# A change to a kernel

A Trainium2 kernel in raw Bass. Each change is traced through the code before it is run; then its result is given, and at the end why.

## The inputs

From the reference program:

~~~python
kernel_name = 'mk_gnn_ffn_d1_gnn_r16_9a5b85'
~~~

The reference program's inputs, by name, type and shape:

~~~text
x: float32 [3125, 256]
src: int32 [103125]
dst: int32 [103125]
L0_gnn_W_in: float32 [256, 256]
L0_gnn_b_in: float32 [256]
L0_gnn_W_out: float32 [256, 256]
L0_gnn_b_out: float32 [256]
L0_ffn_gamma: float32 [256]
L0_ffn_beta: float32 [256]
L0_ffn_Wr: float32 [256, 8]
L0_ffn_br: float32 [8]
L0_ffn_W1: float32 [8, 256, 512]
L0_ffn_b1: float32 [8, 512]
L0_ffn_W2: float32 [8, 512, 256]
L0_ffn_b2: float32 [8, 256]
~~~

## The kernel

This version passes the check below. Parts that the changes do not touch are left out, as marked.

~~~python
from contextlib import ExitStack
import concourse.bass as bass
from concourse import mybir
F32 = mybir.dt.float32
F16 = mybir.dt.float16
I32 = mybir.dt.int32
I16 = mybir.dt.int16
ALU = mybir.AluOpType
ACT = mybir.ActivationFunctionType
AX = mybir.AxisListType
ROUND = 1.5 * 2.0**23
def gnn_ffn(nc, x, src, dst, edges, W_inT, b_in, W_outT, b_out, gamma, beta, Wr, br, W1, b1, W2, b2, out):
    N, D = x.shape
    E = src.shape[0]
    NP = 125
    T = N // NP
# ... lines 17 to 32 left out
    assert N < 2**15 and EC % GRAN == 0
    assert N == NP * T and E % (GRAN * NP) == 0 and (E - SLOTS) % GRAN == 0
    NE, _, H = W1.shape
    HK = H // 128
    TOP = 2
    WP = H // 128
# ... lines 39 to 49 stand in the diff
    EARLY_AT = 2
    XR = 4
    LAG = 3
    HX = 25
    HX_EVERY = 2
    assert N % HX == 0 and T + 1 + HX * HX_EVERY <= 3 * T + 1
    assert FT % FR == 0 and FU < FA - 8
# ... lines 57 to 76 left out
    with ExitStack() as ctx:
# ... lines 78 to 82 left out
        REG = 3126
        adj = sb("adj", [128, T * REG], F16)
        v_a = sb("v_a", [128, T * 2 * D], F16)
        v_b = sb("v_b", [128, T * 2 * D], F16)
        ps = ctx.enter_context(nc.psum_tensor("ps", [128, 8, 512], F32))
        def over(buf, at, n, dt, parts=128):
            size = 4 if dt in (F32, I32) else 2
            assert at % size == 0
            v = buf[0:parts, at // 2:at // 2 + n * size // 2]
            return v if dt == F16 else v.bitcast(dt)
        def of_tile(flat, i, u, at, n):
            dt, size = flat.dtype, 2 if flat.dtype == F16 else 4
            tiles = flat.bitcast(mybir.dt.uint8).rearrange("p (i u b) -> p i u b", i=T // WIN, u=WIN)
# ... lines 96 to 113 left out
        at = (T - WIN) * T * NP * 2
        x_flat = over(adj, at, T * D, F32, NP)
        x_all = x_flat.rearrange("p (t f) -> p t f", t=T)
        at = 0
        def take(n, dt, parts=128):
            nonlocal at
            v = over(adj, at, n, dt, parts)
            at += (n * (4 if dt in (F32, I32) else 2) + 3) // 4 * 4
            return v
# ... lines 123 to 125 left out
        at = (WIN * T * NP * 2 + 3) // 4 * 4
# ... lines 127 to 129 left out
        at = digits_at
# ... lines 131 to 137 left out
        at = end
# ... lines 139 to 171 left out
        at = 0
# ... lines 173 to 183 left out
        XW = 2 * D
# ... lines 185 to 204 left out
        def taker(buf):
            used = [0]
            def take(n, dt, parts=128):
                v = over(buf, used[0], n, dt, parts)
                used[0] += (n * (4 if dt in (F32, I32) else 2) + 3) // 4 * 4
                assert used[0] <= (T * REG * 2 if buf is adj else T * 2 * D * 2), used
                return v
            return take
# ... lines 213 to 219 stand in the diff
        lg = fa(T * NE, F32, NP).rearrange("p (t e) -> p t e", t=T)
        stats2 = fa(6, F32, NP)
        mv_t = fa(2, F32, NP)
        mv2 = fa(2 * T, F32, NP).rearrange("p (t s) -> p t s", s=2)
        ve2, sd2, rt2 = (fa(WIN, F32, NP) for _ in range(3))
        ve3, sd3, rt3 = (fa(1, F32, NP) for _ in range(3))
        rr = fa(T, F32, NP)
        gb_max = fa(2, F32)
        gb_sq = fa(2, F32)
        xn_sq = fa(2, F32)
        xs_scale = fa(2, F32)
        pow_i = fa(NE, I32)
        pow_j = fa(NE, I32)
# ... lines 233 to 239 stand in the diff
        w_top1, w_top2 = fa(T, F32, NP), fa(T, F32, NP)
# ... lines 241 to 247 stand in the diff
        xs_f = fa(WIN * 2 * D, F16)
        xs_r = [xs_f[0:NP, j * 2 * D:(j + 1) * 2 * D] for j in range(WIN)]
        def in_part(part):
            used = [(part * REG + XW) * 2]
            def take(n, dt, parts=128):
                v = over(adj, used[0], n, dt, parts)
                used[0] += (n * (4 if dt in (F32, I32) else 2) + 3) // 4 * 4
                assert used[0] <= (part + 1) * REG * 2, (part, used[0] - (part + 1) * REG * 2)
# ... lines 256 to 281 stand in the diff
        xT16 = [fc(2 * D, F16).rearrange("k (b s) -> k b s", b=2 * DK) for _ in range(XR)]
        h_g = [fc(H, F32) for _ in range(2)]
        h_hi = [fc(H, F16).rearrange("h (b s) -> h b s", b=HK) for _ in range(FR)]
        h_lo = [fc(H, F16).rearrange("h (b s) -> h b s", b=HK) for _ in range(FR)]
        planes_b = fc(GB * CB * PB, F16, NP).rearrange("p (n y c) -> p n y c", y=PB, c=CB)
        at_y = ((T - 1) * REG + XW) * 2
        y_sb = [over(adj, at_y + r * D * 4, D, F32) for r in range(FR)]
        assert XW + 2 * WIN * D <= REG
# ... lines 290 to 311 left out
        S = {n: sem(n) for n in names}
# ... lines 313 to 320 left out
        yc_in = [[sem(f"y{k}_in{i}") for i in range(NB)] for k in range(TOP)]
# ... lines 322 to 326 left out
        DIGITS_AT, KEYS_AT, FIRST_AT, DEGREES_AT = 3, 3, 5, 4
        ROOTS = ((0, 2 * WIN), (2 * WIN, T))
# ... lines 329 to 334 stand in the diff
            w = (u - d) % WIN
            group = i + (u - d - w) // WIN
            return PRIOR[w][0] * group + PRIOR[w][1]
        def need(eng, s, value):
            if not (isinstance(value, int) and value <= 0):
                eng.wait_ge(s, value)
        def loaded(table, most):
            def load(j, eng):
                _, values = nc.values_load_multi_w_load_instructions(
# ... lines 344 to 392 left out
        def step_groups(eng, s, t0, t1, tiles):
            first, end = t0 // WIN, t1 // WIN
            if s > 0:
                loop(eng, first, NE // 2, lambda i: tiles(i, True))
                first = NE // 2
# ... lines 398 to 417 left out
        def _(sp):
# ... lines 419 to 427 left out
            def step(s, t0, t1):
                raw, lo16 = w_spare(step_dest(s))
                if s > 0:
                    sp.wait_ge(S["tile_ps"], s * T)
# ... lines 432 to 435 left out
                def tiles(i, pieces):
                    for u in range(WIN):
# ... lines 438 to 446 left out
                        if pieces and u < WP:
                            sp.wait_ge(S["piece_used"], (s - 1) * NE // 2 * WP + i * WP + (u + 1))
                            piece, shape, b = w_half(s, i, u)
                            to = raw[u % 2]
                            sp.dma_start(to if b == 1 else to.rearrange(shape, b=b), piece).then_inc(piece_in[u % 2], 16)
# ... lines 452 to 485 left out
            def body(i, u, has):
# ... lines 487 to 495 left out
                if has_unit(i, u):
                    e, layer = (u - 1) // 2, (u - 1) % 2
                    part = bass.ds(WIN * i - WIN + PARTS_W[e][layer], 1)
                    if u == 1:
                        sp.wait_ge(S["tile_ps"], LAST + 5 * i)
                        for k in range(2):
                            row = b2[bass.ds(2 * i - 2 + k, 1), :].broadcast_to([128, D])
                            sp.dma_start(b2_part(bass.ds(WIN * i - WIN + PARTS_W[k][0], 1)), row).then_inc(S["b2_in"], 16)
# ... lines 504 to 527 left out
        def _(pool):
# ... lines 529 to 535 left out
            g.iota(iota_x, [[1, 128], [0, SL]], base=0, channel_multiplier=0,
                   allow_small_or_imprecise_dtypes=True).then_inc(S["iotas"], 1)
# ... lines 538 to 544 left out
            def sums(n, done):
# ... lines 546 to 548 left out
                pool.wait_ge(S["hx_ok"], done + 16)
                g.dma_start(hx_dram[part, :], x[part, :], max_dma_last_dim=8192, accum_op=ALU.add).then_inc(S["hx_ok"], 16)
                pool.wait_ge(S["hx_ok"], done + 32)
                g.dma_start(hx_dram[part, :], bass.AP(b_out.tensor, 0, [[0, rows], [1, D]]), accum_op=ALU.add).then_inc(S["hx_ok"], 16)
                pool.wait_ge(S["hx_ok"], done + 48)
            for slot in range(3):
                pool.wait_ge(h_out[slot], H_OUT[slot])
            for n in range(HX):
                pool.wait_ge(S["tile_ps"], T + 1 + n * HX_EVERY)
# ... lines 558 to 597 left out
                    sums(n, 48 * (HX + n))
                pool.wait_ge(S["hx_ok"], 96 * HX)
            pool.wait_ge(S["term_ok"], 1)
            g.memset(ident2, 0.0)
            g.memset(ident16, 0.0)
            g.memset(ones2, 1.0)
            g.memset(tri, 1.0)
            g.iota(iota_e8, [[1, NE]], base=-NE, channel_multiplier=0, allow_small_or_imprecise_dtypes=True)
            g.iota(tile_row, [[1, FT]], base=0, channel_multiplier=0, allow_small_or_imprecise_dtypes=True)
            g.iota(spare_row, [[1, FT]], base=TOP * N, channel_multiplier=0, allow_small_or_imprecise_dtypes=True)
            g.iota(p_plus1, [[0, 1]], base=1, channel_multiplier=1, allow_small_or_imprecise_dtypes=True).then_inc(S["bo_mat"], 1)
            pool.wait_ge(S["bo_mat"], 1)
            g.affine_select(out=ident2, in_=ident2, compare_op=ALU.not_equal, fill=1.0, base=0, pattern=[[-1, 128]], channel_multiplier=1)
            g.affine_select(out=ident16, in_=ident16, compare_op=ALU.not_equal, fill=1.0, base=0, pattern=[[-1, 128]], channel_multiplier=1)
            g.affine_select(out=tri, in_=tri, compare_op=ALU.is_gt, fill=0.0, base=0, pattern=[[1, NP]],
                            channel_multiplier=-1).then_inc(S["pool_const"], 1)
            pool.wait_ge(S["f_const"], 80)
            def body(i, u, has):
                m = 5 * i + u
# ... lines 617 to 626 stand in the diff
                    pool.wait_ge(S["b1_top_ok"], 1)
                    g.partition_all_reduce(b1_all, b1_top, 128, bass.bass_isa.ReduceOp.max).then_inc(S["b1_all_ok"], 1)
            def add_beta(w, slot):
# ... lines 630 to 632 left out
            for r in range(WIN):
                pool.wait_ge(xs_out[r], 16 * (TA // WIN))
            pool.wait_ge(S["idx_ok"], 1)
# ... lines 636 to 664 left out
            pool.wait_ge(S["idx_ok"], 2)
# ... lines 666 to 672 left out
        def _(act):
# ... lines 674 to 682 left out
            def roots(k):
                t0, t1 = ROOTS[k]
                act.wait_ge(S["stats_ok"], k + 1)
                a.activation(rstd[0:NP, t0:t1], ve[0:NP, t0:t1], ACT.Sqrt).then_inc(S["std_ok"], 1)
# ... lines 687 to 710 left out
            def window(r, i, u, slot=None):
# ... lines 712 to 714 left out
                row = bass.ds(r, 1) if not isinstance(r, int) else slice(r, r + 1)
# ... lines 716 to 734 left out
            def high(n0, s, i, u, bank):
                n = n0 + WIN * i + u
                act.wait_ge(S["tile_ps"], n + 1)
# ... lines 738 to 759 left out
            def step(n0, s, t0, t1):
                raw, _ = w_spare(step_dest(s))
                def tiles(i, pieces):
# ... lines 763 to 781 left out
            def body(i, u, has):
# ... lines 783 to 792 left out
                if has(0):
                    act.wait_ge(S["tile_ps"], n + 1)
# ... lines 795 to 806 left out
            def transposed_rows(w, k, used, bank=None):
                act.wait_ge(S["xnT_ps"], w + 1)
                need(act, S["lg_ps"], used)
                a.activation(xnT[k], ps[:, 3 + k if bank is None else bank, 0:DK * 128].rearrange("k (b p) -> k b p", b=DK)[:, :, 0:NP], ACT.Copy).then_inc(S["xnT_ok"], 1)
            def by_partition(planes, n, tiles, done):
                act.wait_ge(S["rt_by_c"], done + 1)
                by_p = planes[:, n, 0:tiles, :]
                a.activation(by_p, by_p, ACT.Copy, scale=p_plus1[0:NP, 0:1]).then_inc(S["rt_done"], 1)
# ... lines 815 to 830 left out
            def between(j):
                if 1 <= j <= WIN:
                    w = T - WIN - 1 + j
                    transposed_rows(w, tail_twin(w), w - 1, ROWS_BANK)
                if j < WIN - 2:
                    high_rows(T - 3 + j, j + 2, NB - 1)
                if j == 13:
                    by_partition(planes_b, 0, FB, GA)
                    by_partition(planes_b, 1, FB, GA + 1)
                if j == 14:
                    by_partition(planes_b, 2, FB, GA + 2)
                    by_partition(planes_b, 3, FB, GA + 3)
                if j == 15:
                    by_partition(planes_b, 4, FB, GA + 4)
                if j == FA + 4:
                    act.wait_ge(S["ex_in"], 1)
                    a.activation(ex2, m2, ACT.Exp).then_inc(S["ex_ok"], 1)
            def transposed(j):
                act.wait_ge(S["xg_T"], j + 1)
                need(act, S["ffn_h"], j - XR + 1)
                a.activation(xT16[j % XR], ps[:, j % 2, :].bitcast(F16)[:, 0:2 * D].rearrange("k (b s) -> k b s", b=2 * DK),
# ... lines 852 to 877 left out
        def _(dve):
# ... lines 879 to 886 left out
            for j in range(COARSE):
                v.tensor_scalar(above[:, j, :], iota_g[0:NP, :], key[0:NP, j:j + 1], None, ALU.is_gt).then_inc(S["above_ok"], 1)
            v.tensor_scalar(ident_16, iota_row, iota_col, None, ALU.is_equal)
            v.tensor_scalar(ident, iota_row, iota_col, None, ALU.is_equal).then_inc(S["ident_ok"], 1)
            def statistics(t0, t1):
# ... lines 892 to 899 left out
                v.tensor_scalar(ve[0:NP, t0:t1], mv[0:NP, t0:t1, 1], 1e-5, None, ALU.add).then_inc(S["stats_ok"], 1)
            def roots(k):
                t0, t1 = ROOTS[k]
# ... lines 903 to 930 left out
            def normalise(n):
                t0, m = PAIRS[n]
                need(dve, S["xT_ps"], n - 2)
                for k in range(m):
                    v.tensor_scalar(x_n[n % 3][0:NP, k * D:(k + 1) * D], x_all[:, t0 + k, :], mv[0:NP, t0 + k, 0:1], rstd[0:NP, t0 + k:t0 + k + 1],
                                    ALU.subtract, ALU.mult).then_inc(S["xn_ok"], 1)
            def features(n):
                t, m = PAIRS[n]
                dve.wait_ge(S["hi_act"], n + 1)
                v.scalar_tensor_tensor(va[:, t:t + m, D:2 * D], h_f[n % 3][0:NP, 0:m * D].rearrange("p (t f) -> p t f", t=m), scale[0:NP, 0:1],
                                       va[:, t:t + m, 0:D], ALU.mult, ALU.subtract).then_inc(S["v_ready"], m)
# ... lines 942 to 964 left out
            def one_hots(r, i, u):
# ... lines 966 to 968 left out
                v.tensor_tensor(one_hot_bq[RB[u]], iota_x[:, None, :, :].broadcast_to(pairs),
                                mine[:, :, None, :].broadcast_to(pairs), ALU.is_equal).then_inc(S["oh_ready"], 1)
            def total(n0, s, i, u, bank):
# ... lines 972 to 974 left out
                v.scalar_tensor_tensor(t_hi[0:NP, :], ps[0:NP, bank, D:2 * D], cinv[0:NP, s, bass.ds(t, 1)], t_hi[0:NP, :],
                                       ALU.mult, ALU.add).then_inc(S["psum_read"], 1)
# ... lines 977 to 983 left out
            def result(s, i, u, dest):
# ... lines 985 to 990 left out
                v.tensor_tensor(lo, t_hi[0:NP, :], hi, ALU.subtract).then_inc(S["v_ready"], 1)
# ... lines 992 to 1035 left out
            dve.sem_inc(S["psum_read"], 5)
# ... lines 1037 to 1040 left out
            def early_low(i, u):
                dve.wait_ge(S["early_hi"], WIN * i + u + 1)
                v.tensor_tensor(v_early[RB[u]][:, D:2 * D], t_hi[0:NP, :], v_early[RB[u]][:, 0:D], ALU.subtract).then_inc(S["v_ready"], 1)
# ... lines 1044 to 1072 left out
            def step(s, dest, t0, t1):
                raw, lo16 = w_spare(step_dest(s))
                def tiles(i, pieces):
                    for u in range(WIN):
# ... lines 1077 to 1079 left out
                        if pieces and u < WP:
# ... lines 1081 to 1085 left out
                            else:
                                dve.wait_ge(S["piece_hi"], count - NE * 2 * 2 + 1)
                                v.scalar_tensor_tensor(lo16, raw[u % 2], sw[:, bass.ds((s - 3) * NE + 2 * i + u // 2, 1)],
                                                       w_hi16[:, :], ALU.mult, ALU.subtract).then_inc(S["piece_used"], 1)
# ... lines 1090 to 1105 left out
            with dve.If(fast == 0):
# ... lines 1107 to 1110 left out
                with dve.Fori(0, STEPS) as s:
                    for part, (t0, count) in enumerate(PARTS):
                        with dve.Fori(0, EC // EU) as i:
                            for u in range(EU):
                                dve.wait_ge(S["e_mm"], s * (2 * EC) + i * EU + (part * EC + u + 1))
                                v.tensor_scalar(oh_e[u][:, 0:count, :], node[:, t0:t0 + count, :], dst_e[:, bass.ds(i * EU + u, 1)], None,
                                                ALU.is_equal).then_inc(S["e_oh"], 1)
# ... lines 1118 to 1163 left out
            def logits(w, k, bank=None):
                dve.wait_ge(S["lg_ps"], w + 1)
                v.tensor_tensor(rows(lg, w), ps[0:NP, 5 + k if bank is None else bank, 0:NE], br_bc[0:NP, :], ALU.add).then_inc(S["lg_ok"], 1)
            def tail_logits(w):
                logits(w, tail_twin(w), LOGITS_BANK)
            def first_choice(t0, t1):
                lg_, tmp, hot, e8 = lg[:, t0:t1, :], tmp1[:, t0:t1, :], oh1[:, t0:t1, :], along_tiles(iota_e8, t1 - t0)
                v.tensor_reduce(m1[:, t0:t1], lg_, AX.X, ALU.max)
                v.drain()
                one_hot(hot, lg_, m1[:, t0:t1], n1[:, t0:t1], tmp, e8)
                v.scalar_tensor_tensor(tmp2[:, t0:t1, :], hot, -3e38, lg_, ALU.mult, ALU.add)
                v.drain()
            def second_choice(t0, t1):
                lg_, tmp, hot, e8 = tmp2[:, t0:t1, :], tmp1[:, t0:t1, :], oh2[:, t0:t1, :], along_tiles(iota_e8, t1 - t0)
                v.tensor_reduce(m2[:, t0:t1], lg_, AX.X, ALU.max)
# ... lines 1179 to 1185 stand in the diff
                v.tensor_tensor(tmp, logits_, m[:, :, None].broadcast_to(tmp.shape), ALU.is_equal)
                v.drain()
                v.tensor_tensor(tmp, tmp, e8, ALU.mult)
                v.drain()
                v.tensor_reduce(n, tmp, AX.X, ALU.min)
# ... lines 1191 to 1226 stand in the diff
                v.tensor_scalar(ends_a[:, 1:NE + 1], ends_of(tiles_a), float(FA), None, ALU.min)
                v.drain()
                v.tensor_tensor(k_a, ends_a[:, 1:NE + 1], ends_a[:, 0:NE], ALU.subtract)
                v.tensor_scalar(base_128, ends_a[:, 0:NE], 128.0, None, ALU.mult)
                v.drain()
                v.tensor_scalar(k_128, k_a, 128.0, None, ALU.mult)
                v.drain()
                tmp = tmp1[:, 0:TA, :]
                v.tensor_tensor(tmp, rank[:, 0:TA, :], along_tiles(k_128, TA), ALU.is_ge)
                v.drain()
                v.scalar_tensor_tensor(tmp, tmp, FAR, rank[:, 0:TA, :], ALU.mult, ALU.add)
                v.drain()
                v.tensor_tensor(tmp, tmp, along_tiles(base_128, TA), ALU.add)
                v.drain()
                for k, oh in enumerate((oh1, oh2)):
                    v.tensor_tensor(sum_a[:, 0:TA, :], oh[:, 0:TA, :], tmp, ALU.mult)
# ... lines 1243 to 1253 stand in the diff
                v.tensor_scalar(totals, totals, ROUND, ROUND, ALU.add, ALU.subtract)
                v.drain()
                v.tensor_tensor(tiles_a, totals, k_a, ALU.subtract)
                v.drain()
                ends = ends_of(tiles_a)
                v.tensor_tensor(totals, ends, totals, ALU.subtract)
                v.drain()
                v.tensor_scalar(base_128, totals, 128.0, 128.0 * FA, ALU.mult, ALU.add)
                v.drain()
                return ends
            def places_b():
# ... lines 1265 to 1271 left out
                first = s_top.rearrange("p (k t) -> p k t", k=TOP)[:, :, 0:TA]
                v.tensor_tensor(first, first, s_top_a[:, 0:TOP * TA].rearrange("p (k t) -> p k t", k=TOP), ALU.min)
                v.drain()
            def slots(top, tiles):
                n = TOP * tiles
                v.tensor_tensor(s_all[:, 0:tiles], top[:, 0:tiles], top[:, tiles:n], ALU.min)
                v.tensor_tensor(s_all[:, tiles:n], top[:, 0:tiles], top[:, tiles:n], ALU.max)
                v.drain()
                v.tensor_scalar(s_tile[:, 0:n], s_all[:, 0:n], 1.0 / 128, 1.0 / 256 - 0.5, ALU.mult, ALU.add)
                v.drain()
                v.tensor_scalar(s_tile[:, 0:n], s_tile[:, 0:n], ROUND, ROUND, ALU.add, ALU.subtract)
                v.drain()
                v.scalar_tensor_tensor(s_pin[:, 0:n], s_tile[:, 0:n], -128.0, s_all[:, 0:n], ALU.mult, ALU.add)
                v.drain()
# ... lines 1286 to 1297 stand in the diff
                v.tensor_tensor(le_tiles[:, 0:count, :], tile_row[:, 0:count, None].broadcast_to([128, count, NE]),
                                ends[:, None, :].broadcast_to([128, count, NE]), ALU.is_ge)
                v.drain()
                v.tensor_reduce(expert[:, 0:count], le_tiles[:, 0:count, :], AX.X, ALU.add)
                v.drain()
                v.tensor_scalar(expert[:, 0:count], expert[:, 0:count], float(NE - 1), None, ALU.min)
                v.drain()
                v.tensor_copy(exp_of[:, first:first + count], expert[:, 0:count])
                v.tensor_scalar(empty[:, 0:count], expert[:, 0:count], 0.5, -0.25, ALU.mult, ALU.add)
                v.drain()
                v.tensor_scalar(empty[:, 0:count], empty[:, 0:count], ROUND, ROUND, ALU.add, ALU.subtract)
                v.drain()
                v.scalar_tensor_tensor(part_of[:, first:first + count], empty[:, 0:count], 3.0, expert[:, 0:count], ALU.mult, ALU.add)
                v.drain().then_inc(S["tables_ok"], 1)
            def rows_of(table, first, count):
                p_, c_, t_, b_, no = (r[:, 0:count] for r in (tok_p, tok_c, tok_t, dest, empty))
                v.tensor_scalar(p_, table[:, 0:count], -1.0, 0.0, ALU.add, ALU.max)
                v.scalar_tensor_tensor(no, table[:, 0:count], 0.0, spare_row[:, first:first + count], ALU.is_equal, ALU.mult)
                v.tensor_copy(c_, table[:, count:2 * count])
                v.drain()
                v.tensor_scalar(b_, c_, float(T), None, ALU.is_ge)
                v.drain()
                v.scalar_tensor_tensor(t_, b_, -float(T), c_, ALU.mult, ALU.add)
                v.scalar_tensor_tensor(b_, b_, float(N), no, ALU.mult, ALU.add)
                v.drain()
                v.scalar_tensor_tensor(idx_g[:, first:first + count], t_, float(NP), p_, ALU.mult, ALU.add)
                v.scalar_tensor_tensor(p_, p_, float(T), t_, ALU.mult, ALU.add)
                v.drain()
                v.tensor_tensor(idx_s[:, first:first + count], p_, b_, ALU.add)
                v.drain().then_inc(S["idx_ok"], 1)
            def low_tile():
                v.tensor_tensor(swap, s_top[:, 0:T], s_all[:, 0:T], ALU.subtract)
                v.tensor_reduce(low_top, s_tile[:, 0:T], AX.X, ALU.max)
                v.drain().then_inc(S["low_in"], 1)
                v.tensor_scalar(swap, swap, 0.0, None, ALU.is_gt)
# ... lines 1333 to 1369 left out
            def low_rows(w, slot):
                dve.wait_ge(S["xhi_ok"], w + 1)
                xs = xs_r[slot]
                v.scalar_tensor_tensor(xs[:, D:2 * D], xn2[slot], xs_scale[0:NP, 0:1], xs[:, 0:D],
                                       ALU.mult, ALU.subtract).then_inc(S["xs_ok"], 1)
            def body(i, u, has):
# ... lines 1376 to 1397 left out
                    normalise2(w, u, rr[:, bass.ds(w, 1)])
                if has(6):
# ... lines 1400 to 1407 stand in the diff
                                           ALU.mult, ALU.add).then_inc(S["psum_read"], 1)
                    v.drain()
# ... lines 1410 to 1413 left out
                    v.scalar_tensor_tensor(x1[:, bass.ds(m, 1), :].rearrange("p a f -> p (a f)"), t_hi[0:NP, :], scale[0:NP, 1:2],
                                           h_ring[0:NP, u % 2, :], ALU.mult, ALU.add).then_inc(S["h_used"], 1)
# ... lines 1416 to 1435 stand in the diff
            v.tensor_copy(rows(mv2, last), mv_t)
            v.tensor_scalar(ve3, mv_t[:, 1:2], 1 + 1e-5, 1e-5 ** 2, ALU.mult, ALU.add)
# ... lines 1438 to 1451 left out
            ends_b = []
            def between(j):
# ... lines 1454 to 1459 left out
                if j == 7:
                    v.drain()
# ... lines 1462 to 1485 stand in the diff
                if j == 16:
                    dve.wait_ge(S["tok_ps"], 2)
                    rows_of(ps[:, 6, 0:PB], FA, FB)
                if j == 18:
                    low_count()
                if j == FA + 8:
# ... lines 1492 to 1494 left out
            def hidden(j, b, e, part):
# ... lines 1496 to 1501 left out
                v.scalar_tensor_tensor(hl, h_g[r], sh[:, bass.ds(e, 1)], hh, ALU.mult, ALU.subtract).then_inc(S["hs_ok"], 1)
# ... lines 1503 to 1521 left out
        def _(pe):
            te = nc.tensor
# ... lines 1524 to 1594 left out
            def group(r):
                for w in range(WIN):
                    n = WIN * (r - 1) + w
                    for u in range(WIN):
                        windows(r, w, u)
                        parts = (0, 0, 0, 8, 16, T) if w == 0 else (0, 5, 10, 15, 20, T)
                        if parts[u] == 0 and parts[u + 1] > 0:
                            if w == 0:
                                pe.wait_ge(S["win_out"], T * r)
                            pe.wait_ge(S["psum_read"], n + 5 if w == 0 else n + 4)
# ... lines 1605 to 1607 left out
                    last.then_inc(S["tile_ps"], 1)
# ... lines 1609 to 1612 left out
            te.matmul(ps[0:1, 7, 0:1], in_windows[0:NP, :], ones_col[0:NP, :], start=True, stop=True).then_inc(S["cover_ps"], 1)
            pe.wait_ge(S["win_out"], NR * T)
            def step(n0, s, source, t0, t1):
                def tiles(i):
                    for u in range(WIN):
                        t = WIN * i + u
                        n = n0 + t
                        pe.wait_ge(S["psum_read"], n + 1)
# ... lines 1621 to 1626 left out
                        last.then_inc(S["tile_ps"], 1)
# ... lines 1628 to 1634 left out
            with pe.If(fast == 0):
                pe.wait_ge(S["psum_read"], LAST + 5)
# ... lines 1637 to 1639 left out
                with pe.Fori(0, STEPS) as s:
                    for part, (t0, count) in enumerate(PARTS):
# ... lines 1642 to 1645 left out
                        with pe.Fori(0, EC // EU) as i:
                            for u in range(EU):
                                pe.wait_ge(S["e_oh"], s * (2 * EC) + i * EU + (part * EC + u + 1))
                                pe.wait_ge(e_gathered[u], s * (32 * EC // EU) + i * 16 + (part * 16 * EC // EU + 16))
                                for t in range(count):
                                    te.matmul(ps[0:NP, t // 2, t % 2 * D:(t % 2 + 1) * D], oh_e[u][:, t, :], rows_e[u], start=False, stop=False)
                                    last = te.matmul(ps[0:NP, 7, t:t + 1], oh_e[u][:, t, :], ones_e, start=False, stop=False)
                                last.then_inc(S["e_mm"], 1)
                        for b, n in banks:
                            last = te.matmul(ps[0:NP, b, 0:n], zeros_e[:, 0:NP], zeros_e[:, 0:n], start=False, stop=True)
# ... lines 1656 to 1668 stand in the diff
                        last = te.matmul(ps[0:NP, RB[u], :], of_tile(adj[0:NP, 0:ADJ], i, u, a * NP, NP),
                                         vb[:, a, :], start=(a == 0), stop=(a == T - 1))
                    last.then_inc(S["tile_ps"], 1)
                if isinstance(i, int) and m == 0:
# ... lines 1673 to 1679 left out
            def transposed_rows(w, slot, k, used, bank=None):
                pe.wait_ge(S["xn2_ok"], w + 1)
                need(pe, S["xnT_ok"], used)
                for b in range(DK):
                    last = te.transpose(ps[:, 3 + k if bank is None else bank, b * 128:b * 128 + NP], xn2[slot][:, b * 128:(b + 1) * 128], ident2[0:NP, 0:NP])
                last.then_inc(S["xnT_ps"], 1)
            def logits(w, k, used, bank=None):
                pe.wait_ge(S["xnT_ok"], w + 1)
                need(pe, S["lg_ok"], used)
                for b in range(DK):
# ... lines 1690 to 1704 stand in the diff
                logits(w, tail_twin(w), w, LOGITS_BANK)
            pe.wait_ge(S["lg_ok"], T - 8)
            tail_rows(T - 6)
            logits(T - 7, tail_twin(T - 7), T - 8, LOGITS_BANK)
            pe.wait_ge(S["psum_read"], LAST + T + 5)
            def between(j):
                if 1 <= j <= 5:
# ... lines 1712 to 1723 stand in the diff
                    positions(6, 0, planes_b, oh_pos_b, (2, 4), False, False, GA)
                if j == 17:
                    positions(6, 0, planes_b, oh_pos_b, (4, 5), False, True, GA).then_inc(S["tok_ps"], 1)
                    pe.wait_ge(S["low_in"], 1)
                    te.transpose(ps[0:1, 7, 320:320 + NP], low_top, ident2[0:NP, 0:NP]).then_inc(S["low_ps"], 1)
            def tables_ready():
                pe.wait_ge(S["tables_ok"], 2)
            pe.wait_ge(S["tables_ok"], 1)
# ... lines 1732 to 1809 left out
        args.append(nc.dram_tensor(name, a.shape, mybir.dt.from_np(a.dtype), kind="ExternalInput").ap())
# ... lines 1811 to 1816 left out
~~~

## The check

Each version is built for the chip and then run in the instruction-level simulator with its race detector on. The run must end, and the outputs must be finite and agree with the reference within bounds. A version can fail by a data race, a semaphore race, a deadlock, NaN or inf, wrong values, a read of memory that it has not written, or a refusal by the build. The simulator fills memory that was never written with NaN and refuses most reads of bytes that still belong to an earlier tile.

## Change 1, to the kernel above

~~~diff
--- before.py
+++ after.py
@@ -39,11 +39,12 @@
     WH = DK * H // 2
     assert DK * H == WP * D and STEPS - 2 == NE // 2 and WP <= WIN - 1 and NE // 2 < WIN and 2 * WH == HK * D
     FT = (TOP * N + NE * 127) // 128
-    TA = 15
+    TA = 13
+    CA = 13
     FA = (TOP * TA * NP - NE * 127 + 127) // 128
     FB = FT - FA
     CB = 10
-    assert T * TOP % CB == 0 and TA * TOP % CB == 0
+    assert T * TOP % CB == 0 and TA * TOP % CA == 0
     FAR = 128.0 * 2048
     FU = 8
     FR = 4
@@ -213,7 +214,7 @@
         fa = taker(v_a)
         ident2 = fa(128, F32)
         ident16 = fa(128, F16)
-        ones2 = fa(128, F32)
+        ones2 = fa(128, F16)
         ga_bc, be_bc = fa(D, F32), fa(D, F32)
         wr_sb = fa(DK * NE, F32).rearrange("k (b e) -> k b e", b=DK)
         br_bc = fa(NE, F32)
@@ -233,7 +234,7 @@
         sh, ih, g1, g2 = (fa(NE, F32) for _ in range(4))
         b1T = fa(NE * HK, F32)
         b1_top, b1_all = fa(NE, F32), fa(NE, F32)
-        tri = fa(NP, F32, NP)
+        tri = fa(128, F16, NP)[:, 0:NP]
         iota_e8 = fa(NE, F32, NP)
         tile_row, spare_row = fa(FT, F32), fa(FT, F32)
         p_plus1 = fa(1, F32)
@@ -241,7 +242,8 @@
         idx_g, idx_s = fa(FT, I32), fa(FT, I32)
         exp_of, part_of = fa(FT, I32), fa(FT, I32)
         low_scatters = fa(1, I32, 1)
-        oh1, oh2, tmp1, tmp2, both, rank = (fa(T * NE, F32, NP).rearrange("p (t e) -> p t e", t=T) for _ in range(6))
+        oh1, oh2, tmp1, tmp2, rank = (fa(T * NE, F32, NP).rearrange("p (t e) -> p t e", t=T) for _ in range(5))
+        both = fa(T * NE, F16, NP).rearrange("p (t e) -> p t e", t=T)
         m1, m2, n1, ex2, den, swap, w_a, w_b = (fa(T, F32, NP) for _ in range(8))
         xn2 = [fa(D, F32, NP) for _ in range(WIN)]
         xnT = [fa(DK * NP, F32).rearrange("k (b p) -> k b p", b=DK) for _ in range(2)]
@@ -256,26 +258,28 @@
                 return v
             return take
         p4, p19, p20, p21, p22, p23 = (in_part(part) for part in (4, 19, 20, 21, 22, 23))
-        GA, GB = TOP * TA // CB, TOP * T // CB
+        GA, GB = TOP * TA // CA, TOP * T // CB
         PA, PB = 2 * FA, 2 * FB
-        def by_position(take):
-            return take(128 * CB, F16, NP).rearrange("p (x c) -> p x c", c=CB)
-        oh_pos_a = [by_position(p4), by_position(p4), by_position(p19)]
-        oh_pos_b = oh_pos_a[0:2] + [oh_pos_a[2], over(adj, (19 * REG + XW) * 2 + 256 * CB, 128 * CB, F16, NP).rearrange("p (x c) -> p x c", c=CB),
-                                    by_position(p23)]
-        planes_a = p19(GA * CB * PA, F16, NP).rearrange("p (n y c) -> p n y c", y=PA, c=CB)
-        iota_xc = by_position(p22)
-        sum_a, sum_b = (p20(T * NE, F32, NP).rearrange("p (t e) -> p t e", t=T) for _ in range(2))
+        def by_position(take, c):
+            return take(128 * c, F16, NP).rearrange("p (x c) -> p x c", c=c)
+        a4, a19 = in_part(4), in_part(19)
+        oh_pos_a = [by_position(a4, CA), by_position(a19, CA)]
+        planes_a = a4(GA * CA * PA, F16, NP).rearrange("p (n y c) -> p n y c", y=PA, c=CA)
+        oh_pos_b = [by_position(take, CB) for take in (p4, p4, p19, p19, p23)]
+        iota_xa = by_position(p21, CA)
+        iota_xc = by_position(p22, CB)
+        sum_a = p20(T * NE, F32, NP).rearrange("p (t e) -> p t e", t=T)
         s_top, s_top_a, s_all, s_tile, s_pin = (p20(T * TOP, F32, NP) for _ in range(5))
         pin16, tile16, chunk16 = (p20(T * TOP, F16, NP).rearrange("p (n c) -> p n c", c=CB) for _ in range(3))
-        chunk16_a = p20(TA * TOP, F16, NP).rearrange("p (n c) -> p n c", c=CB)
-        per_p = p20(2 * NE, F32, NP).rearrange("p (a e) -> p a e", a=2)
-        totals, tiles_a, tiles_b, tiles_c, k_a, k_128, base_128 = (p20(NE, F32) for _ in range(7))
+        chunk16_a = p20(TA * TOP, F16, NP).rearrange("p (n c) -> p n c", c=CA)
+        pin16_a, tile16_a = (row.rearrange("p n c -> p (n c)")[:, 0:GA * CA].rearrange("p (n c) -> p n c", c=CA) for row in (pin16, tile16))
+        ones_8 = p20(NE, F32)
+        totals, tiles_a, tiles_b, k_a, k_128, base_128 = (p20(NE, F32) for _ in range(6))
         ends_a = p20(NE + 1, F32)
         low_top = p20(1, F32, NP)
         low_end = p20(1, F32, 1)
         tok_p, tok_c, tok_t, dest, empty, expert = (p21(FB, F32) for _ in range(6))
-        le_tiles = p21(FB * NE, F32).rearrange("p (j e) -> p j e", e=NE)
+        le_tiles = p22(FB * NE, F32).rearrange("p (j e) -> p j e", e=NE)
         fc = taker(v_b)
         assert FU == 8
         x_g = [over(adj, ((9 if u < 4 else 14) * REG + XW) * 2 + u % 4 * 4 * D, 2 * D, F16) for u in range(FU)]
@@ -329,6 +333,7 @@
         PRIOR = [(2, 0), (2, 0), (1, 0), (2, 1), (2, 1)]
         LAST = (STEPS - 1) * T
         ROWS_BANK, LOGITS_BANK = 6, 7
+        POS_BANK, POS_AT = 7, 300
         def ring(d, u):
             return RB[(u - d) % WIN]
         def uses(i, u, d):
@@ -617,10 +622,13 @@
                 if has(5):
                     add_beta(m - 5, u)
                 if isinstance(i, int) and m == T - 3:
+                    pool.wait_ge(S["tile_ps"], LAST + T - 3)
+                    g.iota(iota_xa, [[1, 128], [0, CA]], base=0, channel_multiplier=0, allow_small_or_imprecise_dtypes=True)
+                    g.memset(ones_8, 1.0)
+                    g.iota(chunk16_a.rearrange("p n c -> p (n c)"), [[T, TOP], [1, TA]], base=0, channel_multiplier=0,
+                           allow_small_or_imprecise_dtypes=True).then_inc(S["rt_const"], 1)
                     pool.wait_ge(S["tile_ps"], LAST + T - 2)
                     g.iota(iota_xc, [[1, 128], [0, CB]], base=0, channel_multiplier=0, allow_small_or_imprecise_dtypes=True)
-                    g.iota(chunk16_a.rearrange("p n c -> p (n c)"), [[T, TOP], [1, TA]], base=0, channel_multiplier=0,
-                           allow_small_or_imprecise_dtypes=True)
                     g.iota(chunk16, [[CB, T * TOP // CB], [1, CB]], base=0, channel_multiplier=0,
                            allow_small_or_imprecise_dtypes=True).then_inc(S["rt_const"], 1)
                 if isinstance(i, int) and m == WIN - 1:
@@ -1179,7 +1187,7 @@
                 v.drain()
                 one_hot(hot, lg_, m2[:, t0:t1], n1[:, t0:t1], tmp, e8)
                 v.tensor_tensor(both[:, t0:t1, :], oh1[:, t0:t1, :], hot, ALU.add)
-                v.drain()
+                v.drain().then_inc(S["cnt_in"], 1)
             def along_tiles(row, count):
                 return row[0:NP, None, :].broadcast_to([NP, count, NE])
             def one_hot(out_, logits_, m, n, tmp, e8):
@@ -1191,36 +1199,16 @@
                 v.drain()
                 v.tensor_tensor(out_, e8, n[:, :, None].broadcast_to(tmp.shape), ALU.is_equal)
                 v.drain()
-            def counts(part, t0, t1):
-                v.tensor_reduce(per_p[:, part, :], both[:, t0:t1, :].rearrange("p t e -> p e t"), AX.X, ALU.add).then_inc(S["cnt_in"], 1)
-            def prefix(t0, t1):
-                src_, d = both, 1
-                bufs = [sum_a, sum_b]
-                while d < t1 - t0:
-                    dst_ = bufs[0]
-                    v.tensor_tensor(dst_[:, t0 + d:t1, :], src_[:, t0 + d:t1, :], src_[:, t0:t1 - d, :], ALU.add)
-                    v.tensor_copy(dst_[:, t0:t0 + d, :], src_[:, t0:t0 + d, :])
-                    v.drain()
-                    src_, d = dst_, 2 * d
-                    bufs = bufs[::-1]
-                v.tensor_tensor(rank[:, t0:t1, :], src_[:, t0:t1, :], both[:, t0:t1, :], ALU.subtract)
-                v.drain()
             def ends_of(count):
-                src_, d = count, 1
-                bufs = [tiles_b, tiles_c]
-                while d < NE:
-                    dst_ = bufs[0]
-                    v.tensor_tensor(dst_[:, d:NE], src_[:, d:NE], src_[:, 0:NE - d], ALU.add)
-                    v.tensor_copy(dst_[:, 0:d], src_[:, 0:d])
-                    v.drain()
-                    src_, d = dst_, 2 * d
-                    bufs = bufs[::-1]
-                return src_
+                v.tensor_tensor_scan(tiles_b, ones_8, count, 0.0, ALU.mult, ALU.add)
+                v.drain()
+                return tiles_b
             def place_a():
                 dve.wait_ge(S["cnt_ok"], 1)
                 v.memset(ends_a[:, 0:1], 0.0)
-                v.tensor_tensor(rank[:, 0:TA, :], rank[:, 0:TA, :], along_tiles(ps[:, 7, 0:NE], TA), ALU.add)
-                v.tensor_scalar(totals, ps[:, 7, 8:8 + NE], 1.0 / 128, 1.0 / 256 - 0.5, ALU.mult, ALU.add)
+                dve.wait_ge(S["rt_const"], 1)
+                v.tensor_copy(rank[:, 0:TA, :], ps[0:NP, 7, 0:TA * NE].rearrange("p (t e) -> p t e", e=NE))
+                v.tensor_scalar(totals, ps[:, 7, 256:256 + NE], 1.0 / 128, 1.0 / 256 - 0.5, ALU.mult, ALU.add)
                 v.drain()
                 v.tensor_scalar(tiles_a, totals, ROUND, ROUND, ALU.add, ALU.subtract)
                 v.drain()
@@ -1243,11 +1231,10 @@
                     v.drain()
                     v.tensor_reduce(s_top_a[:, k * TA:(k + 1) * TA], sum_a[:, 0:TA, :], AX.X, ALU.add)
                     v.drain()
-                slots(s_top_a, TA)
             def place_b():
                 dve.wait_ge(S["cnt_ok"], 2)
-                v.tensor_tensor(rank[:, TA:T, :], rank[:, TA:T, :], along_tiles(ps[:, 7, 300:300 + NE], T - TA), ALU.add)
-                v.tensor_scalar(totals, ps[:, 7, 308:308 + NE], 127.0, 1.0 / 128, ALU.add, ALU.mult)
+                v.tensor_copy(rank[:, TA:T, :], ps[0:NP, 7, 0:(T - TA) * NE].rearrange("p (t e) -> p t e", e=NE))
+                v.tensor_scalar(totals, ps[:, 7, 256:256 + NE], 127.0, 1.0 / 128, ALU.add, ALU.mult)
                 v.drain()
                 v.tensor_scalar(totals, totals, 1.0 / 256 - 0.5, None, ALU.add)
                 v.drain()
@@ -1286,12 +1273,12 @@
                 v.tensor_copy(pin16.rearrange("p n c -> p (n c)")[:, 0:n], s_pin[:, 0:n])
                 v.tensor_copy(tile16.rearrange("p n c -> p (n c)")[:, 0:n], s_tile[:, 0:n])
                 v.drain()
-            def one_plane(planes, n, first, count, oh, chunk):
+            def one_plane(planes, n, first, count, oh, iota, tiles, pins, chunk):
                 def along(row, width):
-                    return row[:, n:n + 1, :].broadcast_to([NP, width, CB])
+                    return row[:, n:n + 1, :].broadcast_to([NP, width, row.shape[2]])
                 by_p, by_c = planes[:, n, 0:count, :], planes[:, n, count:2 * count, :]
-                v.tensor_tensor(by_p, iota_xc[:, first:first + count, :], along(tile16, count), ALU.is_equal)
-                v.tensor_tensor(oh, iota_xc, along(pin16, 128), ALU.is_equal)
+                v.tensor_tensor(by_p, iota[:, first:first + count, :], along(tiles, count), ALU.is_equal)
+                v.tensor_tensor(oh, iota, along(pins, 128), ALU.is_equal)
                 v.drain()
                 v.tensor_tensor(by_c, by_p, along(chunk, count), ALU.mult).then_inc(S["rt_by_c"], 1)
             def experts_of(count, ends, first):
@@ -1400,8 +1387,7 @@
                     low_rows(m - 6, (u - 6) % WIN)
                 if isinstance(i, int) and m == T - 1:
                     dve.wait_ge(S["tok_ps"], 1)
-                    rows_of(ps[:, 2, 0:PA], 0, FA)
-                    experts_of(FA, ends_a[:, 1:NE + 1], 0)
+                    rows_of(ps[:, POS_BANK, POS_AT:POS_AT + PA], 0, FA)
                 if has(0):
                     dve.wait_ge(S["hi_ok"], n + 1)
                     v.scalar_tensor_tensor(t_hi[0:NP, :], ps[0:NP, RB[u], D:2 * D], cinv[0:NP, STEPS - 1, bass.ds(m, 1)], t_hi[0:NP, :],
@@ -1416,20 +1402,16 @@
                     v.drain()
                 if isinstance(i, int) and m == WIN - 1:
                     scales()
-                if isinstance(i, int) and m == T - 5:
-                    first_choice(0, TA - 2)
-                if isinstance(i, int) and m == T - 4:
-                    second_choice(0, TA - 2)
-                if isinstance(i, int) and m == T - 3:
-                    first_choice(TA - 2, TA)
-                    second_choice(TA - 2, TA)
-                    counts(0, 0, TA)
-                    prefix(0, TA)
-                if isinstance(i, int) and m == T - 2:
+                if isinstance(i, int) and m == TA + 7:
+                    first_choice(0, TA)
+                    second_choice(0, TA)
+                if isinstance(i, int) and m == TA + 8:
                     place_a()
-                    dve.wait_ge(S["rt_const"], 1)
+                if isinstance(i, int) and m == TA + 9:
+                    slots(s_top_a, TA)
                     for c in range(GA):
-                        one_plane(planes_a, c, 0, FA, oh_pos_a[c], chunk16_a)
+                        one_plane(planes_a, c, 0, FA, oh_pos_a[c], iota_xa, tile16_a, pin16_a, chunk16_a)
+                    experts_of(FA, ends_a[:, 1:NE + 1], 0)
             last_step(dve, body)
             last = T - 1
             statistics2(last)
@@ -1462,24 +1444,21 @@
                     first_choice(TA, T)
                 if j == 8:
                     second_choice(TA, T)
-                    counts(1, TA, T)
-                if j == 9:
                     v.tensor_tensor(m2, m2, m1, ALU.subtract)
                     v.drain().then_inc(S["ex_in"], 1)
-                    prefix(TA, T)
-                if j == 10:
+                if j == 9:
                     ends_b.append(place_b())
                     places_b()
                 if j == 11:
                     slots(s_top, T)
                 if j == 12:
-                    one_plane(planes_b, 0, FA, FB, oh_pos_b[0], chunk16)
-                    one_plane(planes_b, 1, FA, FB, oh_pos_b[1], chunk16)
+                    one_plane(planes_b, 0, FA, FB, oh_pos_b[0], iota_xc, tile16, pin16, chunk16)
+                    one_plane(planes_b, 1, FA, FB, oh_pos_b[1], iota_xc, tile16, pin16, chunk16)
                 if j == 13:
-                    one_plane(planes_b, 2, FA, FB, oh_pos_b[2], chunk16)
-                    one_plane(planes_b, 3, FA, FB, oh_pos_b[3], chunk16)
+                    one_plane(planes_b, 2, FA, FB, oh_pos_b[2], iota_xc, tile16, pin16, chunk16)
+                    one_plane(planes_b, 3, FA, FB, oh_pos_b[3], iota_xc, tile16, pin16, chunk16)
                 if j == 14:
-                    one_plane(planes_b, 4, FA, FB, oh_pos_b[4], chunk16)
+                    one_plane(planes_b, 4, FA, FB, oh_pos_b[4], iota_xc, tile16, pin16, chunk16)
                     low_tile()
                 if j == 15:
                     experts_of(FB, ends_b[0], FA)
@@ -1656,13 +1635,32 @@
                         last.then_inc(S["e_acc"], 1)
             pe.wait_ge(S["term_ok"], 1)
             pe.wait_ge(S["psum_read"], LAST + 5)
+            def positions(bank, col, planes, hots, groups, first, ends, done):
+                for n in range(*groups):
+                    pe.wait_ge(S["rt_done"], done + n + 1)
+                    for c in range(hots[n].shape[2]):
+                        last = te.matmul(ps[:, bank, col:col + planes.shape[2]], hots[n][:, :, c], planes[:, n, :, c],
+                                         start=(first and n == groups[0] and c == 0), stop=(ends and n == groups[1] - 1 and c == hots[n].shape[2] - 1))
+                return last
+            def ranks(t0, t1):
+                at = ps[0:NP, 7, 0:(t1 - t0) * NE]
+                te.matmul(at, tri[0:64, :], both[0:64, t0:t1, :].rearrange("p t e -> p (t e)"), start=True, stop=False)
+                for d in range(1, t1):
+                    t = max(d, t0)
+                    te.matmul(at[:, (t - t0) * NE:(t1 - t0) * NE], ones2[0:NP, 0:NP], both[:, t - d:t1 - d, :].rearrange("p t e -> p (t e)"),
+                              start=False, stop=False)
+                te.matmul(at, tri[64:NP, :], both[64:NP, t0:t1, :].rearrange("p t e -> p (t e)"), start=False, stop=True)
+                for t in range(t1):
+                    last = te.matmul(ps[:, 7, 256:256 + NE], ones2[0:NP, :], both[:, t, :], start=(t == 0), stop=(t == t1 - 1))
+                last.then_inc(S["cnt_ok"], 1)
             def body(i, u, has):
                 m = 5 * i + u
                 n = LAST + m
-                if isinstance(i, int) and m == T - 1:
+                if isinstance(i, int) and m == TA + 9:
                     pe.wait_ge(S["cnt_in"], 1)
-                    te.matmul(ps[0:NP, 7, 0:NE], tri, per_p[:, 0, :], start=True, stop=True)
-                    te.matmul(ps[:, 7, 8:8 + NE], ones2[0:NP, :], per_p[:, 0, :], start=True, stop=True).then_inc(S["cnt_ok"], 1)
+                    ranks(0, TA)
+                if isinstance(i, int) and m == TA + 11:
+                    positions(POS_BANK, POS_AT, planes_a, oh_pos_a, (0, GA), True, True, 0).then_inc(S["tok_ps"], 1)
                 if has(0):
                     pe.wait_ge(S["psum_read"], n + 4)
                     for a in range(T):
@@ -1690,15 +1688,6 @@
                     last = te.matmul(ps[0:NP, 5 + k if bank is None else bank, 0:NE], xnT[k][:, b, :], wr_sb[:, b, :], start=(b == 0), stop=(b == DK - 1))
                 last.then_inc(S["lg_ps"], 1)
             last_step(pe, body)
-            def positions(bank, col, planes, hots, groups, first, ends, done):
-                for n in range(*groups):
-                    pe.wait_ge(S["rt_done"], done + n + 1)
-                    for c in range(CB):
-                        last = te.matmul(ps[:, bank, col:col + planes.shape[2]], hots[n][:, :, c], planes[:, n, :, c],
-                                         start=(first and n == groups[0] and c == 0), stop=(ends and n == groups[1] - 1 and c == CB - 1))
-                return last
-            pe.wait_ge(S["psum_read"], LAST + T + 3)
-            positions(2, 0, planes_a, oh_pos_a, (0, GA), True, True, 0).then_inc(S["tok_ps"], 1)
             def tail_rows(w):
                 transposed_rows(w, w % WIN, tail_twin(w), w, ROWS_BANK)
             def tail_logits(w):
@@ -1712,12 +1701,9 @@
                     tail_rows(T - 6 + j)
                 if 2 <= j <= 7:
                     tail_logits(T - 8 + j)
-                if j == 10:
+                if j == 9:
                     pe.wait_ge(S["cnt_in"], 2)
-                    te.matmul(ps[0:NP, 7, 300:300 + NE], tri, per_p[:, 1, :], start=True, stop=False)
-                    te.matmul(ps[0:NP, 7, 300:300 + NE], ones2[0:NP, 0:NP], per_p[:, 0, :], start=False, stop=True)
-                    te.matmul(ps[:, 7, 308:308 + NE], ones2[0:NP, :], per_p[:, 1, :], start=True, stop=False)
-                    te.matmul(ps[:, 7, 308:308 + NE], ones2[0:NP, :], per_p[:, 0, :], start=False, stop=True).then_inc(S["cnt_ok"], 1)
+                    ranks(TA, T)
                 if j == 15:
                     positions(6, 0, planes_b, oh_pos_b, (0, 2), True, False, GA)
                 if j == 16:
~~~

### Trace

1. Hunks in order.
- Constants: TA 15→13, new CA=13.
- `ones2`, `tri` and `both` become fp16.
- Position buffers are re-carved: `a4`, `a19`, `iota_xa` in part 21, `le_tiles` moved to part 22, new `ones_8` in part 20, `per_p`, `sum_b` and `tiles_c` gone. POS_BANK=7, POS_AT=300.
- Pool: one constants block becomes two, each with `rt_const` +1, at m == T-3.
- `second_choice` now increments `cnt_in`; `counts` and `prefix` are removed; `ends_of` is a scan.
- `place_a` gains the `rt_const` wait and reads bank 7; `place_b` likewise reads bank 7.
- `one_plane` takes its iota and rows as arguments.
- DVE body schedule moves to m = TA+7, TA+8, TA+9.
- PE: `positions` moves into the body, `ranks` is new, the waits `psum_read, LAST+T+3` go, tail `ranks` at j == 9.

2. Numbers. REG is 3126 and NP is 125, and the PE split `(0, 5, 10, 15, 20, T)` fits T=25, WIN=5. `ps` has 512 columns per bank and tiles use `D:2*D`, so D=256. The old columns `8:8+NE`, and the `assert STEPS - 2 == NE // 2 and NE // 2 < WIN`, fit NE=8. Then FT=(6250+1016)//128=56, FA=(3250-1016+127)//128=18, FB=38, GA=26//13=2, PA=36, PB=76. The asserts hold: 26%13=0, and FU=8 < FA-8=10.

3. Space per part: 6252-1024=5228 bytes.
- a4: 128·13·2=3328, plus planes_a 2·13·36·2=1872, gives 5200.
- a19: 3328. p4 and p19: 2·2560=5120 each. p23: 2560.
- p21: 3328+6·152=4240. p22: 2560+1216=3776.
- p20: 800+1000+300+52+32+192+36+8=2420.
All fit. In v_a every changed size shrinks.

4. Operand rules. `tri[0:64]` and `tri[64:NP]` start at partitions 0 and 64, matching `both`. Both operands are fp16, and counts of 0, 1 or 2 are exact in it. Outputs are 13·8=104 columns at 0, 8 at 256 and 36 at 300: all inside one 2 KiB bank. Any `ones2` uses in omitted lines cannot be checked.

5. Does `ranks` count properly? For t0=0, the first matmul with start covers all 104 columns. Distance d adds tile t-d to tile t for d=1..12. The closing one adds partitions 64..124. The second group's start clears bits in bank 7 only after the first group has finished, and nothing later adds to it. For t0=13, d=1 covers all twelve tiles from `both[:, 12:24]`; d=20 gives t=20 with columns 56..95 from tiles 0..4. The exclusive ranks come out right.

6. Are the reused parts free? `iota_xa` in part 21 follows `tile_ps >= LAST+22`, so tiles 0..21 are done. `le_tiles` in part 22 is first written by DVE at m=22, after its `hi_ok, n+1`. ACT reads tile 22 only after `tile_ps >= LAST+23`. That write is placed after the matmul reads.

7. `iota_xc` and `chunk16` now carry the second `rt_const` increment, yet no printed wait asks for 2. Does DVE reach j=12 unordered? DVE first needs the logits of tiles up to 24. These come through PE's `xn2_ok` waits, and Pool's `add_beta(24)` follows the iotas on Pool's queue. The increment inside `add_beta` is not printed, so this chain is likely, not proved.

8. DVE/PE ordering around `place_a`. DVE m=20 runs `first_choice(0,13)` and `second_choice(0,13)`, `cnt_in`=1. PE waits for `cnt_in` 1 at the start of m=TA+9=22, then runs `ranks` and raises `cnt_ok` to 1. DVE waits for this at m=TA+8=21. PE reaches body 22 once tile 21 and its body's row work are done. PE's lag for rows is 6: after the body, the tail begins at `tail_rows(T - 6)`=19, so body 24 did 18. Body 21 therefore transposes row 15, which needs DVE body 20 only. This wait can be met.

9. Now the moved `rt_const` wait. `place_a` holds `dve.wait_ge(S["rt_const"], 1)` and runs on DVE at m=21. The first increment is on Pool under `m == T - 3`, so m=22. Within that Pool body the preceding statement is `if has(5): add_beta(m - 5, u)`, that is `add_beta(17, 2)`. What does it need from DVE?

10. Beta is added to the normalised row in slot 2. DVE writes that row by `normalise2(w, u, rr[:, bass.ds(w, 1)])`. Slots go by `w % WIN`, as `transposed_rows(w, w % WIN, ...)` shows, and DVE passes slot u. So w is congruent to m modulo 5. It cannot be m itself, since x1[m] is formed later in the same body, after `has(0)`. It precedes `has(6)` work on m-6, so w=m-5. Row 17 is thus normalised in DVE body 22.

11. The cycle:
- DVE body 21, in `place_a`, waits for `rt_const` >= 1.
- Pool raises `rt_const` only after `add_beta(17)` in its body 22.
- `add_beta(17)` needs `normalise2(17)`, which is in DVE body 22, behind the blocked wait.
The deciding wait in `add_beta` is in the three omitted lines, but without it Pool would add beta to a row not yet written. The earlier code waited at DVE m=T-2=23, after `normalise2(17)`, so its block closed; with TA+8=21 it does not. The later increment (second block) is further behind on the same queue, so it cannot help.

12. Could another increment satisfy it? The only printed `rt_const` increments are the two at Pool m=22. The old version's wait for 1 guarded iota_xc and chunk16, so an earlier increment would have made that wait worthless.

13. The remaining places. Bank 7 now holds positions at 300..335, read by DVE's `rows_of` at m=24. PE's tail `logits(T - 7, ..., LOGITS_BANK)` writes bank 7 after `lg_ok >= T-8`=17. DVE body 24 supplies that through `logits(16)`, whose place relative to `rows_of` is omitted. If it stands earlier, PE writes bank 7 while DVE reads it; the Trainium skill's PSUM page says two engines on one bank and quadrant raise a collision even at disjoint columns. The old read was of bank 2. This is a possible second fault.

14. PE's `positions` at m=TA+11=24 waits for `rt_done` 2 before tile 24's matmuls. Where ACT runs `by_partition` for planes_a is omitted. If it followed tile 24's read there would be another cycle; nothing printed decides it.

15. Weighing. The rt_const cycle is met first, in body 21 of the last step, and does not depend on timing: DVE stands at `rt_const`, Pool at row 17, and PE and ACT then run dry. The bank 7 overlap comes only in body 24. The forecast is a hang; the remaining doubt is in the omitted lines of `add_beta` and the DVE body.

Verdict before the run: it deadlocks (chance of passing: 17 in 100).

### Result

The version failed with a data race.

~~~text
PsumBankConflict: PSUM bank conflict (core 0): PE WRITE(ps) and the earlier PE WRITE(ps) both use PSUM bank 7, partitions 0-31, and nothing orders them: the earlier instruction is PE instruction #5232 and engine PE is only synchronized with PE instructions through #5200. PSUM collision: two Tensor Engine matmuls from different row tiles (stationary operands at SBUF partitions 0 and 64, tiling mode 64x128) write the same PSUM bank quadrant (partitions 0-124 and 0-124) without ordering. The PE array runs different row tiles of one tiling mode concurrently; on trn2 this is NRT error 1004 (PSUM_COLLISION) at 4 or more fp32 columns per matmul and silently wrong sums at 1-2 columns.
Prior Instruction I-16035 :  PE Matmult wait:S[cnt_in]>=1 out=[dt.float32@ps_set+3584:[[4096, 125], [1, 104]]] in=[dt.float16@v_a_set+5314:[[12800, 64], [1, 104]], dt.float16@v_a_set+2394:[[12800, 64], [1, 125]]] start_tensor_calc=True stop_tensor_calc=False tile_size=(64, 128) tile_position=(0, 0) 
Current Instruction I-16048 :  PE Matmult out=[dt.float32@ps_set+3584:[[4096, 125], [1, 104]]] in=[dt.float16@v_a_set+824514:[[12800, 61], [1, 104]], dt.float16@v_a_set+821594:[[12800, 61], [1, 125]]] start_tensor_calc=False stop_tensor_calc=True tile_size=(64, 128) tile_position=(64, 0) 
~~~

## Trying a fix

The message names two PE writes of `ranks(0, TA)` to bank 7, columns 0..103. I-16035 uses `tri[0:64, :]`, row tile (0, 0); I-16048 uses `tri[64:NP, :]`, row tile (64, 0). PE is synchronized only through #5200, so nothing orders #5232 behind the first; queue order does not order different row tiles of one tiling mode. The change's split set this off. Both full-width matmuls can use all 125 rows: halving `tri` and adding it twice keeps the sum and both flags. The same `ranks` serves the tail. Steps 9 to 11 likely show a hidden cycle, so the first constants must precede `add_beta(17)`. Step 13's bank 7 read must end before `logits(T - 7)`; the `psum_read` wait supplies that. Step 7's second count gets its own wait.

~~~diff
--- before.py
+++ after.py
@@ -607,5 +607,5 @@
             g.memset(ident16, 0.0)
             g.memset(ones2, 1.0)
-            g.memset(tri, 1.0)
+            g.memset(tri, 0.5)
             g.iota(iota_e8, [[1, NE]], base=-NE, channel_multiplier=0, allow_small_or_imprecise_dtypes=True)
             g.iota(tile_row, [[1, FT]], base=0, channel_multiplier=0, allow_small_or_imprecise_dtypes=True)
@@ -620,6 +620,4 @@
             def body(i, u, has):
                 m = 5 * i + u
-                if has(5):
-                    add_beta(m - 5, u)
                 if isinstance(i, int) and m == T - 3:
                     pool.wait_ge(S["tile_ps"], LAST + T - 3)
@@ -628,4 +626,7 @@
                     g.iota(chunk16_a.rearrange("p n c -> p (n c)"), [[T, TOP], [1, TA]], base=0, channel_multiplier=0,
                            allow_small_or_imprecise_dtypes=True).then_inc(S["rt_const"], 1)
+                if has(5):
+                    add_beta(m - 5, u)
+                if isinstance(i, int) and m == T - 3:
                     pool.wait_ge(S["tile_ps"], LAST + T - 2)
                     g.iota(iota_xc, [[1, 128], [0, CB]], base=0, channel_multiplier=0, allow_small_or_imprecise_dtypes=True)
@@ -1453,4 +1454,5 @@
                     slots(s_top, T)
                 if j == 12:
+                    dve.wait_ge(S["rt_const"], 2)
                     one_plane(planes_b, 0, FA, FB, oh_pos_b[0], iota_xc, tile16, pin16, chunk16)
                     one_plane(planes_b, 1, FA, FB, oh_pos_b[1], iota_xc, tile16, pin16, chunk16)
@@ -1645,10 +1647,10 @@
             def ranks(t0, t1):
                 at = ps[0:NP, 7, 0:(t1 - t0) * NE]
-                te.matmul(at, tri[0:64, :], both[0:64, t0:t1, :].rearrange("p t e -> p (t e)"), start=True, stop=False)
+                te.matmul(at, tri, both[:, t0:t1, :].rearrange("p t e -> p (t e)"), start=True, stop=False)
                 for d in range(1, t1):
                     t = max(d, t0)
                     te.matmul(at[:, (t - t0) * NE:(t1 - t0) * NE], ones2[0:NP, 0:NP], both[:, t - d:t1 - d, :].rearrange("p t e -> p (t e)"),
                               start=False, stop=False)
-                te.matmul(at, tri[64:NP, :], both[64:NP, t0:t1, :].rearrange("p t e -> p (t e)"), start=False, stop=True)
+                te.matmul(at, tri, both[:, t0:t1, :].rearrange("p t e -> p (t e)"), start=False, stop=True)
                 for t in range(t1):
                     last = te.matmul(ps[:, 7, 256:256 + NE], ones2[0:NP, :], both[:, t, :], start=(t == 0), stop=(t == t1 - 1))
@@ -1695,6 +1697,6 @@
             pe.wait_ge(S["lg_ok"], T - 8)
             tail_rows(T - 6)
+            pe.wait_ge(S["psum_read"], LAST + T + 5)
             logits(T - 7, tail_twin(T - 7), T - 8, LOGITS_BANK)
-            pe.wait_ge(S["psum_read"], LAST + T + 5)
             def between(j):
                 if 1 <= j <= 5:
~~~

Every matmul of `ranks` now spans 125 rows from partition 0, so no second row tile exists, and halves of 0, 1 or 2 are exact in fp16. The early constants need only tile 21, and the moved `psum_read` wait needs only DVE body 24, so neither should close a cycle. The main doubt is the left-out ACT order for `planes_a`: if its `by_partition` follows tile 24, PE body 24 hangs on `rt_done`. Chance of passing: 62 in 100.

The patched version deadlocked.

~~~text
DeadlockException: Deadlock detected!
simulate(): machine quiescent with 13 timeline(s) still parked — deadlock:
  Core 0: PL waits for DVE, DVE waits for PE, PE waits for PL.
  The program has branches, so an instruction said to be still to come may never run.
  Core 0: PL is stuck at I-1827 (EventSemaphore, just before kernel.py:649): idx_ok (Sem170) is 1 and must be >= 2. DVE I-9752 (Drain, just after kernel.py:1314) would add 1, but comes 24 instructions after I-9705, where DVE is stuck.
  Core 0: DVE is stuck at I-9705 (EventSemaphore, just before kernel.py:1488): ffn_y (Sem193) is 13 and must be >= 14. PE I-17896 (Matmult, kernel.py:1751) would add 1, but comes 49 instructions after I-17824, where PE is stuck; 42 more instructions would add to it.
[cut]
~~~

### A second try, on top of the first

The first fault is gone: `ranks` and the last step now run through, and a second fault that it hid shows. Pool stands at `idx_ok` 2, which only `rows_of(..., FA, FB)` at DVE j == 16 raises; DVE stands at `ffn_y` 14, 24 instructions earlier; PE waits for Pool, likely for the gather of tile 18 (the message is cut). TA = 13 lowered FA from 22 to 18, so Pool runs out of known rows four tiles sooner, yet the second part's `positions` and `rows_of` stayed at their old j. PE needs tile 18 before it finishes the fourteenth product, and DVE needs that product before it gives tile 18's index. This repair brings the chain from `slots` to `rows_of` forward. DVE, ACT and PE move two steps together, since moving `rows_of` alone could outrun `tok_ps` 2.

~~~diff
--- before.py
+++ after.py
@@ -844,11 +844,11 @@
                 if j < WIN - 2:
                     high_rows(T - 3 + j, j + 2, NB - 1)
-                if j == 13:
+                if j == 11:
                     by_partition(planes_b, 0, FB, GA)
                     by_partition(planes_b, 1, FB, GA + 1)
-                if j == 14:
+                if j == 12:
                     by_partition(planes_b, 2, FB, GA + 2)
                     by_partition(planes_b, 3, FB, GA + 3)
-                if j == 15:
+                if j == 13:
                     by_partition(planes_b, 4, FB, GA + 4)
                 if j == FA + 4:
@@ -1451,19 +1451,18 @@
                     ends_b.append(place_b())
                     places_b()
-                if j == 11:
+                if j == 10:
                     slots(s_top, T)
-                if j == 12:
                     dve.wait_ge(S["rt_const"], 2)
                     one_plane(planes_b, 0, FA, FB, oh_pos_b[0], iota_xc, tile16, pin16, chunk16)
                     one_plane(planes_b, 1, FA, FB, oh_pos_b[1], iota_xc, tile16, pin16, chunk16)
-                if j == 13:
+                if j == 11:
                     one_plane(planes_b, 2, FA, FB, oh_pos_b[2], iota_xc, tile16, pin16, chunk16)
                     one_plane(planes_b, 3, FA, FB, oh_pos_b[3], iota_xc, tile16, pin16, chunk16)
-                if j == 14:
+                if j == 12:
                     one_plane(planes_b, 4, FA, FB, oh_pos_b[4], iota_xc, tile16, pin16, chunk16)
                     low_tile()
-                if j == 15:
+                if j == 13:
                     experts_of(FB, ends_b[0], FA)
-                if j == 16:
+                if j == 14:
                     dve.wait_ge(S["tok_ps"], 2)
                     rows_of(ps[:, 6, 0:PB], FA, FB)
@@ -1707,9 +1706,9 @@
                     pe.wait_ge(S["cnt_in"], 2)
                     ranks(TA, T)
+                if j == 13:
+                    positions(6, 0, planes_b, oh_pos_b, (0, 2), True, False, GA)
+                if j == 14:
+                    positions(6, 0, planes_b, oh_pos_b, (2, 4), False, False, GA)
                 if j == 15:
-                    positions(6, 0, planes_b, oh_pos_b, (0, 2), True, False, GA)
-                if j == 16:
-                    positions(6, 0, planes_b, oh_pos_b, (2, 4), False, False, GA)
-                if j == 17:
                     positions(6, 0, planes_b, oh_pos_b, (4, 5), False, True, GA).then_inc(S["tok_ps"], 1)
                     pe.wait_ge(S["low_in"], 1)
~~~

All three engines keep their distances from the planes onward, and DVE gives the second indices two tiles before the wait on which it stood, so Pool should reach tile 18 in time. The planes still follow `slots` in program order. The risk is in the left-out FFN loops: PE may count j so that `positions` still falls too late, or a later count tied to FA = 18 may fail once this hang is gone. Chance of passing: 66 in 100.

The patched version passed the check.

The run confirms that the row-tile race and the FFN hang are gone; it was not run on a chip. The patch cures both. Moving `psum_read` gives up overlap of `logits(T - 7)` with DVE body 24. No run tested that hunk, the moved constants or the `rt_const` 2 wait alone. Try 1's "#5232 behind the first" is wrong: #5232 is the first. Try 2 guessed at the left-out FFN loops.

## Why change 1 failed

The operands that start at partitions 0 and 64 here, of 64 and 61 rows, lie in two row tiles of one tiling mode, and such tiles may run at once. The Trainium skill's page on PSUM says that software must synchronize different row tiles on one bank. Before the change the printed matmuls on `tri` took all its rows from partition 0, so PE's queue order was enough. With 0.5 in `tri`, 0.5 + 0.5 restores each weight of 1 exactly.

The second fault follows another rule: the second part's indices must exist before the pipeline's first tile beyond FA is needed to finish a product that the same indices stand behind. FA = 22 left enough tiles in front of DVE j == 16; FA = 18 did not. The message shows that Pool waits for DVE, DVE for PE and PE for Pool; that PE stood before tile 18 is inferred, since the message is cut before PE's wait and the FFN loops are left out.

Harm on a chip from the first fault is unclear. Errors are measured for such row tiles, but whether the twelve matmuls between these two, over 125 partitions, keep them apart is not settled here.

The trace in hindsight. Step 4 was where it went wrong. It wrote "`tri[0:64]` and `tri[64:NP]` start at partitions 0 and 64, matching `both`" and checked only dtype, exactness and bank size. It passed over what those starts select and that `ranks` has no wait between the two matmuls. Step 5 checked their sums and stopped there.

Step 2 worked out FA=18 but checked only asserts. No step asked whether DVE j == 16 was still early enough for tile 18, so the second hang was missed.

Step 15 is also false in "met first". `place_a` waits for `cnt_ok` 1 before `rt_const`, and `cnt_ok` comes only at the end of `ranks`, so the racing pair is issued before the supposed cycle can close.

The cycle of steps 9 to 11 is likely real, but not run. The patched version lacks it: the first constants block stands before `add_beta(17)`. The bank 7 overlap of step 13 is also not run; the patched version orders it with the earlier `psum_read` wait. The hang that step 14 left open did not occur.

To carry over. When a change splits a matmul's contraction at partition 32, 64 or 96, check whether two of the resulting row tiles of one tiling mode write one PSUM bank and quadrant with no wait or explicit drain between them; sharing the PE queue is not enough. When it also shrinks the first part of a pipelined job, check that the second part's indices are still ready before the first part runs out.
